# A change to a kernel

A Trainium2 kernel in raw Bass. Each change is traced through the code before it is run; then its result is given, and at the end why.

## The inputs

From the reference program:

~~~python
kernel_name = 'mk_adaln_d2_jaxref_r8_97fc39'
~~~

The reference program's inputs, by name, type and shape:

~~~text
L0_attn_x: float32 [4, 1024, 128]
L0_attn_norm1_g: float32 [128]
L0_attn_norm1_b: float32 [128]
L0_attn_qkv_w: float32 [384, 128]
L0_attn_proj_w: float32 [128, 128]
L0_attn_proj_b: float32 [128]
L0_attn_norm2_g: float32 [128]
L0_attn_norm2_b: float32 [128]
L0_attn_fc1_w: float32 [512, 128]
L0_attn_fc1_b: float32 [512]
L0_attn_fc2_w: float32 [128, 512]
L0_attn_fc2_b: float32 [128]
L0_ffn_shared_up: float32 [2, 64, 128]
L0_ffn_shared_down: float32 [2, 128, 64]
L0_ffn_routed_up: float32 [16, 64, 128]
L0_ffn_routed_down: float32 [16, 128, 64]
L0_ffn_router_w: float32 [16, 128]
L0_c: float32 [4, 128]
L0_wmod: float32 [128, 768]
L1_attn_ln_gamma: float32 [128]
L1_attn_ln_beta: float32 [128]
L1_attn_Wq: float32 [128, 1024]
L1_attn_Wk: float32 [128, 1024]
L1_attn_Wv: float32 [128, 1024]
L1_attn_Wo: float32 [1024, 128]
L1_ffn_gate_W: float32 [8, 128]
L1_ffn_w1_e: float32 [8, 128, 512]
L1_ffn_w3_e: float32 [8, 128, 512]
L1_ffn_w2_e: float32 [8, 512, 128]
L1_ffn_w1_s: float32 [8, 128, 64]
L1_ffn_w3_s: float32 [8, 128, 64]
L1_ffn_w2_s: float32 [8, 64, 128]
L1_c: float32 [4, 128]
L1_wmod: float32 [128, 768]
~~~

## The kernel

This version passes the check below. Parts that the changes do not touch are left out, as marked.

~~~python
from contextlib import ExitStack
import numpy as np
import concourse.bass as bass
from concourse import mybir
F32 = mybir.dt.float32
F32R = mybir.dt.float32r
BF16 = mybir.dt.bfloat16
ACT = mybir.ActivationFunctionType
ALU = mybir.AluOpType
AX = mybir.AxisListType
B, N, D = 4, 1024, 128
T = N // 128
HALF = 512
NHALF = N // HALF
TPH = T // NHALF
EPS_LN = 1e-5
EPS_ATTN = 1e-6
H0, DH0 = 16, 8
HID = 512
FC = HID // 128
E0, K0, SH0 = 16, 4, 2
CH0 = (E0 + SH0) // 2
H1, DH1 = 16, 64
PAIRS = H1 // 2
E1, K1N, F1 = 8, 2, 512
EX1 = E1 + 1
FCH = F1 // 128
UNITS = FCH * NHALF
WBUF = 2
NEXT = 1
RING = 4
NINV = 4
MODS = 6
GW = 16
NAUX = 32
MROW = 96
KEXACT = MROW + 2
ST_AT, EXP_AT, PV_AT, COPIED_AT, NORM_AT, UNIT_AT = 1, 1, RING, 1, 3, 2
ADD_AT, SUM_AT = 4, 2
MAX_TILES = [([], []), ([], []), ([], [0]), ([1], [2]), ([3], [4]), ([5], [6]), ([7], []), ([], [])]
C_IDENT, C_DIST, C_MASK, C_SLOPE = 0, 128, 256, 384
C_SELB = C_SLOPE + 2 * H1
C_SELD = C_SELB + (CH0 - 1) * 128
C_AUXQ = C_SELD + (EX1 + 1) * 128
C_END = C_AUXQ + N
def split12(x):
    x = x.astype(np.float32)
    c = (x * np.float32(4097)).astype(np.float32)
    hi = (c - (c - x)).astype(np.float32)
    return hi, (x - hi).astype(np.float32)
def cut8(x):
    return (x.astype(np.float32).view(np.uint32) & np.uint32(0xFFFF0000)).view(np.float32)
# ... lines 53 to 84 left out
LN_TAGS = ["a2", "b0", "c0", "c1", "d0"]
TR_TAGS = ["a1", "a2", "b0", "c1", "d0"]
BATCH_SEMS = (
# ... lines 88 to 103 left out
def network(nc, a):
    auxrows = nc.dram_tensor("auxrows", [H1, NAUX, N], F32).ap()
    ctx = ExitStack()
    with ctx:
        def sb(name, shape, dt=F32):
            return ctx.enter_context(nc.sbuf_tensor(name, shape, dt))
        S = {n: ctx.enter_context(nc.semaphore(n)) for n in BATCH_SEMS}
        first, last = S[BATCH_SEMS[0]].num, S[BATCH_SEMS[-1]].num
        assert last - first == len(BATCH_SEMS) - 1
        G = {n: ctx.enter_context(nc.semaphore(n)) for n in
# ... lines 114 to 142 left out
        hT = sb("hT", [128, N])
        A = sb("A", [128, 8, N])
# ... lines 145 to 147 left out
        mv = sb("mv", [128, T, 2])
        veps = sb("veps", [128, T])
        rstd = sb("rstd", [128, T])
        rmax = sb("rmax", [128, 3, T])
        rlog = sb("rlog", [128, T, GW])
        rexp = sb("rexp", [128, T, GW])
        prob = sb("prob", [128, 2, T, GW + 8])
        top8 = sb("top8", [128, T, 8])
        hit = sb("hit", [128, T, GW + 8])
        gate = sb("gate", [128, 3, T, GW])
        gparts = sb("gparts", [128, T, 3 * GW], BF16)
        grows = sb("grows", [128, N], BF16)
        whead = [sb(f"whead{s}", [128, 3 * DH1]) for s in range(2)]
        Ka = [sb(f"Ka{s}", [128, N], F32R) for s in range(2)]
        Kb = [sb(f"Kb{s}", [128, N], F32R) for s in range(2)]
        Qa = [sb(f"Qa{s}", [128, N], F32R) for s in range(2)]
        Qb = [sb(f"Qb{s}", [128, N], F32R) for s in range(2)]
        V1 = [sb(f"V1{s}", [128, T, DH1]) for s in range(2)]
        ones = sb("ones", [128, DH1])
        sinv = [sb(f"sinv{s}", [128, HALF]) for s in range(2)]
        pfull = sb("pfull", [128, RING, N])
        R = sb("R", [128, 6, N], F32R)
        opair = sb("opair", [128, N])
        spair = sb("spair", [128, N])
        small = opair[:, 0:256].rearrange("p (a b) -> p a b", b=128)
        mhalf = sb("mhalf", [128, NHALF, T])
        mneg = sb("mneg", [128, T])
        mparts = sb("mparts", [128, T, 2], BF16)
        wex = [sb(f"wex{i}", [128, 3 * F1]) for i in range(WBUF)]
        P = ctx.enter_context(nc.psum_tensor("P", [128, 8, HALF], F32))
        def tok_(t):
            return t.rearrange("p (t d) -> p t d", d=D)
# ... lines 180 to 192 left out
        def banks(i, n=2, rows=slice(0, 128)):
            return P[rows, i:i + n, :].rearrange("p a b -> p (a b)")
        def tiles(i):
            return P[:, i:i + 2, :].rearrange("p a (t d) -> p (a t) d", d=D)
        def half(t, i):
            return t[:, i * HALF:(i + 1) * HALF]
        def tok(t):
            return t.rearrange("p (t d) -> p t d", d=D)
        def over(v, shape):
            return v.unsqueeze(1).to_broadcast(shape)
        def col(v, n):
            return v.unsqueeze(2).to_broadcast([128, T, n])
        vpsum = P[:, 5, :].rearrange("p (t d) -> p t d", d=DH1)
        def bank_t(i, t):
            return P[:, i + t // TPH, (t % TPH) * D:(t % TPH + 1) * D]
        def end_batch(e, b):
            e.drain().then_inc(G["batch_ended"], 1)
            v = e.snap(b + 2) if not isinstance(b, int) else b + 2
            e.wait_ge(G["batch_open"], v)
            e.sem_inc(G["passed"], 1)
        block = ctx.enter_context(nc.Block())
        NLOAD = 11
        NSET, NPOOL = 2, 7
        @block.sync
        def _(sp):
            sp.dma_start(cT[:, :, :], a["cT"]).then_inc(G["modw_in"], 16)
            sp.dma_start(modb[:, :, :].rearrange("p a b -> p (a b)"), a["wmod"]).then_inc(G["modw_in"], 16)
            def load_rows(b):
                sp.dma_start(A[:, 5, :].rearrange("p (t d) -> p t d", d=D), a["x"][b]).then_inc(S["next_in"], 16)
            def load_mods(b):
                sp.dma_start(modnext, a["modrows"].rearrange("b (m d) -> b m d", d=D)[b, 0:2].partition_broadcast(128)).then_inc(S["next_mod"], 16)
# ... lines 224 to 237 left out
            def meet(v):
                sp.wait_ge(G["batch_ended"], v)
                sp.sem_inc(G["passed"], 1)
                sp.sem_clear(range(first, last + 1))
                sp.drain().then_inc(G["batch_open"], 1)
            sp.wait_ge(G["aux_kept"], 16)
            sp.wait_ge(G["modT_copied"], 7)
            sp.wait_ge(G["set_done"], NSET)
            sp.wait_ge(G["pool_set"], NPOOL)
            sp.wait_ge(S["next_in"], 16)
            sp.wait_ge(S["next_mod"], 16)
            meet(4)
            with sp.Fori(0, B) as b:
                v = sp.snap(b * 16 + 16)
                sp.wait_ge(G["x_out"], v)
                sp.sem_inc(G["passed"], 1)
                sp.dma_start(x[:, :, :], a["x"][b]).then_inc(S["x_in"], 16)
                sp.dma_start(modb[:, :, :], a["modrows"].rearrange("b (m d) -> b m d", d=D)[b].partition_broadcast(128)).then_inc(S["mod_in"], 16)
                def load_head(g, s):
                    sp.dma_start(whead[s][:, :], a["whead"][g]).then_inc(S[f"wh_in{s}"], 16)
                def load_aux(g, s):
                    sp.dma_start(Ka[s][64:96, :].bitcast(F32), auxrows[g]).then_inc(S[f"aux_in{s}"], 16)
                load_head(0, 0)
                load_head(1, 1)
                load_aux(0, 0)
                load_aux(1, 1)
                for e in range(WBUF):
                    sp.dma_start(wex[e][:, :], a["wex"][e]).then_inc(S[f"w1_in{e}"], 16)
                with sp.Fori(0, PAIRS - 1) as p:
                    va, vb = sp.snap(2 * p + 1), sp.snap(2 * p + 2)
                    ua, ub = sp.snap(2 * T * p + T + ST_AT), sp.snap(2 * T * p + 2 * T + ST_AT)
                    sp.wait_ge(S["v_mm"], va)
                    sp.sem_inc(G["passed"], 1)
                    load_head(2 * p + 2, 0)
                    sp.wait_ge(S["st_mm"], ua)
                    sp.sem_inc(G["passed"], 1)
                    load_aux(2 * p + 2, 0)
                    sp.wait_ge(S["v_mm"], vb)
                    sp.sem_inc(G["passed"], 1)
                    load_head(2 * p + 3, 1)
                    sp.wait_ge(S["st_mm"], ub)
                    sp.sem_inc(G["passed"], 1)
                    load_aux(2 * p + 3, 1)
                sp.wait_ge(S["o1_mm"], T)
                load_rows((b + 1) % B)
                load_mods((b + 1) % B)
                with sp.Fori(0, (EX1 - 1) // WBUF - 1) as r:
                    vs = [sp.snap(3 * (r * WBUF + i + 1)) for i in range(WBUF)]
                    for i in range(WBUF):
                        sp.wait_ge(S["w_low"], vs[i])
                        sp.sem_inc(G["passed"], 1)
                        sp.dma_start(wex[i][:, :], a["wex"][(r + 1) * WBUF + i]).then_inc(S[f"w1_in{i}"], 16)
# ... lines 290 to 302 left out
        def _(pool):
# ... lines 304 to 311 left out
            def front_root(r, nth):
                pool.wait_ge(S["f_eps"], 2 * r + nth)
                pool.tensor_tensor(rstd[:, 0:2], veps[:, 0:2], halfneg[:, 0:2], ALU.pow).then_inc(S["f_rstd"], 1)
# ... lines 315 to 323 left out
            with pool.Fori(0, B) as b:
                def scale(out, w, m, sem):
                    pool.tensor_tensor(out, w, over(modb[:, m, :], list(w.shape)), ALU.mult).then_inc(S[sem], 1)
# ... lines 327 to 329 left out
                def inverse_root(tag):
                    for i in range(NHALF):
                        ts = slice(i * TPH, (i + 1) * TPH)
                        pool.wait_ge(S["ln_eps"], NHALF * LN_TAGS.index(tag) + i + 1)
                        pool.tensor_tensor(rstd[:, ts], veps[:, ts], halfneg[:, ts], ALU.pow).then_inc(S["ln_rstd"], 1)
# ... lines 335 to 338 left out
                def add_head(s, n):
                    for j in range(1, T):
                        k = T * n + j
                        pool.wait_ge(S["exp_done"], k + 1 + EXP_AT)
                        if j == 1:
                            pool.wait_ge(S["sum_mm"], n - 1 + SUM_AT)
                            pool.tensor_tensor(psum8[s][:, :], pfull[:, 0, :], pfull[:, 1, :], ALU.add).then_inc(S["p_added"], 1)
                        else:
                            pool.wait_ge(S["p_added"], (T - 1) * n + j - 1 + ADD_AT)
                            pool.tensor_tensor(psum8[s][:, :], psum8[s][:, :], pfull[:, j % RING, :], ALU.add).then_inc(S["p_added"], 1)
                pool.sem_inc(S["p_added"], ADD_AT)
                pool.sem_inc(S["sum_mm"], SUM_AT)
# ... lines 351 to 354 left out
                def low_weights(n, q, m):
                    pool.wait_ge(S["w_high"], 3 * n + m + 1)
                    cols = slice(m * F1, (m + 1) * F1)
                    pool.tensor_tensor(wl[q][:, cols], wex[q][:, cols], wh[q][:, cols].bitcast(F32), ALU.subtract).then_inc(S["w_low"], 1)
                def expert(n, q, r=None):
                    for u in range(UNITS):
                        i = u % 2
                        if r is not None and u in (2, 6):
                            front_root(r, 1 if u == 2 else 2)
                        pool.wait_ge(S["silu_done"], n * UNITS + u + 1 + UNIT_AT)
                        if u == 0:
                            pool.wait_ge(S["gates_in"], n * NHALF + NHALF)
                        pool.wait_ge(S["gu_done"], n * UNITS + u - 1 + UNIT_AT)
                        pool.tensor_tensor(half(gsilu, i), half(silu, i), half(gatesb[q], i), ALU.mult).then_inc(S["silu_gated"], 1)
                        if NEXT < u <= NEXT + 3:
                            low_weights(n + 1, 1 - q, u - NEXT - 1)
# ... lines 371 to 379 left out
        def _(dve):
            tens = [128, T, D]
            cst = A[:, 0:5, :].rearrange("p a b -> p (a b)")
            def half_moments(tag, i, src):
                nth = NHALF * LN_TAGS.index(tag) + i
                for t in range(i * TPH, (i + 1) * TPH):
                    dve.bn_stats(stats[:, t, :], src[:, t, :]).then_inc(S["ln_moments"], 1)
                dve.wait_ge(S["ln_moments"], (2 * nth + 1) * TPH)
                for t in range(i * TPH, (i + 1) * TPH):
                    dve.bn_aggr(mv[:, t, :], stats[:, t, :]).then_inc(S["ln_moments"], 1)
                dve.wait_ge(S["ln_moments"], (2 * nth + 2) * TPH)
                ts = slice(i * TPH, (i + 1) * TPH)
                dve.tensor_scalar(veps[:, ts], mv[:, ts, 1], EPS_LN, None, ALU.add).then_inc(S["ln_eps"], 1)
            def half_norm(tag, i, src, dst):
                dve.wait_ge(S["ln_rstd"], NHALF * LN_TAGS.index(tag) + i + 1)
                for t in range(i * TPH, (i + 1) * TPH):
                    dve.tensor_scalar(dst[:, t, :], src[:, t, :], mv[:, t, 0:1], rstd[:, t:t + 1],
                                      ALU.subtract, ALU.mult).then_inc(S["ln_norm"], 1)
            def residual(dst, bank, src, i, sem):
                ts = slice(i * TPH, (i + 1) * TPH)
                dve.tensor_tensor(dst[:, ts, :], P[:, bank + i, :].rearrange("p (t d) -> p t d", d=D), src[:, ts, :], ALU.add).then_inc(S[sem], 1)
                dve.wait_ge(S[sem], i + 1)
            def hT_half(tag, bank, scale, bias):
                dve.wait_ge(S["turned"], NHALF * TR_TAGS.index(tag) + 1)
                dve.tensor_scalar(half(hT, 0), P[:, bank, :], scale, bias, ALU.mult, ALU.add).then_inc(S["hT_dve"], 1)
            def router(tag, n, k, bank, bank2, table, factor):
                logits = P[:, bank, 0:T * n].rearrange("p (t e) -> p t e", e=n)
# ... lines 407 to 441 left out
            def moments(src, r, nth):
                dve.sem_inc(G["passed"], 1)
                for i in range(2):
                    dve.bn_stats(stats[:, i, :], src[:, 2 * r + i, :]).then_inc(S["f_moments"], 1)
                dve.wait_ge(S["f_moments"], 8 * r + 4 * nth - 2)
                dve.sem_inc(G["passed"], 1)
                for i in range(2):
                    dve.bn_aggr(mv[:, i, :], stats[:, i, :]).then_inc(S["f_moments"], 1)
                dve.wait_ge(S["f_moments"], 8 * r + 4 * nth)
                dve.tensor_scalar(veps[:, 0:2], mv[:, 0:2, 1], EPS_LN, None, ALU.add).then_inc(S["f_eps"], 1)
            def scaled(dst, src, r, nth, sem):
                dve.wait_ge(S["f_rstd"], 2 * r + nth)
                for i in range(2):
                    dve.tensor_scalar(dst[:, 2 * r + i, :], src[:, 2 * r + i, :], mv[:, i, 0:1], rstd[:, i:i + 1],
                                      ALU.subtract, ALU.mult).then_inc(S[sem], 1)
# ... lines 457 to 473 left out
            def first_moments(src, nth):
                for t in range(T):
                    dve.bn_stats(stats[:, t, :], src[:, t, :]).then_inc(S["f_moments"], 1)
                dve.wait_ge(S["f_moments"], (2 * nth - 1) * T)
                for t in range(T):
                    dve.bn_aggr(mv[:, t, :], stats[:, t, :]).then_inc(S["f_moments"], 1)
                dve.wait_ge(S["f_moments"], 2 * nth * T)
                dve.tensor_scalar(veps[:, :], mv[:, :, 1], EPS_LN, None, ALU.add).then_inc(S["f_eps"], 1)
            def first_norm(dst, src, nth, sem):
                dve.wait_ge(S["f_rstd"], nth)
                for t in range(T):
                    dve.tensor_scalar(dst[:, t, :], src[:, t, :], mv[:, t, 0:1], rstd[:, t:t + 1],
                                      ALU.subtract, ALU.mult).then_inc(S[sem], 1)
# ... lines 487 to 538 left out
            with dve.Fori(0, B) as b:
# ... lines 540 to 572 left out
                for i in range(NHALF):
                    dve.wait_ge(S["proj_mm"], (i + 1) * TPH)
                    residual(x1, 4, h, i, "x1_done")
                    half_moments("a2", i, x1)
# ... lines 577 to 587 left out
                for i in range(NHALF):
                    dve.wait_ge(S["fc2_mm"], (i + 1) * TPH)
                    residual(x, 4, x, i, "xa_done")
                    half_moments("b0", i, x)
# ... lines 592 to 607 left out
                for i in range(NHALF):
                    half_norm("c0", i, x, xn)
                    ts = slice(i * TPH, (i + 1) * TPH)
                    part = [128, TPH, D]
                    dve.wait_ge(S["ln_norm"], LN_TAGS.index("c0") * T + (i + 1) * TPH)
                    dve.tensor_tensor(h[:, ts, :], xn[:, ts, :], over(modb[:, MODS + 1, :], part), ALU.mult).then_inc(S["modulated"], 1)
                    dve.wait_ge(S["modulated"], 2 * i + 1)
# ... lines 615 to 620 left out
                def invert(s, n, c):
                    if c == 0:
                        dve.wait_ge(S["s_copied"], n + 1)
                    cols = slice(c * HALF // NINV, (c + 1) * HALF // NINV)
                    dve.reciprocal(sinv[s][:, cols], sinv[s][:, cols]).then_inc(S["s_inv"], 1)
                def normed(s, n, p):
                    dve.wait_ge(S["s_inv"], (n + 1) * NINV)
                    dve.wait_ge(S["o_copied"], n + 1 + COPIED_AT)
                    for i in range(NHALF):
                        rows = slice(64 * i, 64 * i + 64)
                        dve.tensor_tensor(half(A[64 * s:64 * s + 64, p, :], i), ohead[s][rows, :], sinv[s][rows, :], ALU.mult).then_inc(S["o_norm"], 1)
                def prep(s, n, done=None, pair=None):
                    dve.wait_ge(S["st_mm"], T * (n - 1) + ST_AT if not (isinstance(n, int) and n == 0) else ST_AT)
                    dve.wait_ge(S["q_hi"], n + 1)
                    dve.tensor_tensor(Qb[s][0:64, :], banks(6, 2, slice(0, 64)), Qa[s][0:64, :].bitcast(F32), ALU.subtract).then_inc(S["q_lo"], 1)
                    dve.wait_ge(S["k_hi"], n + 1)
                    dve.tensor_tensor(Kb[s][64:128, :], banks(6, 2, slice(64, 128)), Ka[s][0:64, :].bitcast(F32), ALU.subtract).then_inc(S["k_lo"], 1)
                    for t in range(T):
                        for i in range(NHALF):
                            dve.wait_ge(S["max_mm"], (n * T + t) * NHALF + i + 1)
                            dve.tensor_reduce(mhalf[:, i, t:t + 1], P[:, 6 + i, :], AX.X, ALU.max, negate=True).then_inc(S["max_red"], 1)
                    dve.wait_ge(S["max_red"], (n + 1) * T * NHALF)
                    dve.tensor_tensor(mneg[:, :], mhalf[:, 0, :], mhalf[:, 1, :], ALU.min).then_inc(S["max_both"], 1)
# ... lines 644 to 661 left out
                for i in range(NHALF):
                    dve.wait_ge(S["o1_mm"], (i + 1) * TPH)
                    residual(x, 0, x, i, "xc_done")
                    half_moments("d0", i, x)
# ... lines 666 to 670 left out
                def low_unit(c, i):
                    dve.wait_ge(S["gu_high"], c + 1)
                    dve.wait_ge(S["downd_mm"], c - 1 + UNIT_AT)
                    dve.tensor_tensor(half(gul, i), half(gu, i), half(guh, i).bitcast(F32), ALU.subtract).then_inc(S["gu_low"], 1)
                def expert(n, r=None, parts=()):
                    for u in range(UNITS):
                        c, i = n * UNITS + u, u % 2
                        for at, part in parts:
                            if at == u:
                                front(r, part)
                        if not (isinstance(c, int) and c == 0):
                            low_unit(c - 1, 1 - i)
                        dve.wait_ge(S["w3_mm"], c + 1)
                        dve.wait_ge(S["silu_gated"], c + 1 + UNIT_AT)
                        dve.wait_ge(S["gu_low"], c - 1 + UNIT_AT)
                        dve.tensor_tensor(half(gu, i), P[:, 4 + i, :], half(gsilu, i), ALU.mult).then_inc(S["gu_done"], 1)
                dve.wait_ge(S["hT_high"], 1)
                dve.tensor_tensor(hTl[:, :], hT[:, :], hTh[:, :].bitcast(F32), ALU.subtract).then_inc(S["hT_low"], 1)
                dve.sem_inc(S["gu_done"], UNIT_AT)
                dve.sem_inc(S["gu_low"], UNIT_AT)
# ... lines 691 to 701 left out
        def _(act):
# ... lines 703 to 705 left out
            def hT_half(tag, bank, scale, bias):
                act.wait_ge(S["vec_copied"], 1)
                act.wait_ge(S["turned"], NHALF * TR_TAGS.index(tag) + 2)
                act.activation(half(hT, 1), P[:, bank + 1, :], ACT.Identity, bias=bias, scale=scale).then_inc(S["hT_act"], 1)
            act.wait_ge(G["set_done"], NSET)
            act.wait_ge(G["pool_set"], NPOOL)
            end_batch(act, -1)
            with act.Fori(0, B) as b:
# ... lines 714 to 718 left out
                act.wait_ge(S["o0_turned"], 2)
                act.activation(half(A[:, 7, :], 1), P[:, 7, :], ACT.Copy).then_inc(S["o0_done_a"], 1)
                hT_half("a2", 0, vecs[:, 2:3], vecs[:, 3:4])
                for u in range(FC * NHALF):
                    c, i = u // NHALF, u % NHALF
                    act.wait_ge(S["fc1_mm"], u + 1)
                    act.activation(half(A[:, c, :], i), P[:, 2 + u % 2, :], ACT.Gelu, bias=vecs[:, 4 + c:5 + c]).then_inc(S["fc1_act"], 1)
                hT_half("b0", 6, modv[:, 4:5], modv[:, 3:4])
                act.wait_ge(S["rb_sub"], 1)
                act.activation(rexp[:, :, 0:E0], rlog[:, :, 0:E0], ACT.Exp).then_inc(S["rb_exp"], 1)
                for u in range(CH0 * NHALF):
                    act.wait_ge(S["up_mm"], u + 1)
                    if u >= 4:
                        if u - 4 < NHALF:
                            act.wait_ge(S["downb_mm"], u - 4 + 1)
                        else:
                            act.wait_ge(S["up_gated"], u - 4 - NHALF + 1)
                    act.activation(A[:, (u % 4) // 2, (u % 2) * HALF:(u % 2 + 1) * HALF], P[:, 2 + u % 3, :], ACT.Gelu).then_inc(S["up_act"], 1)
                hT_half("c1", 6, vecs[:, 4 + FC:5 + FC], vecs[:, 5 + FC:6 + FC])
                def values(s, n):
                    act.wait_ge(S["v_mm"], n + 1)
                    act.wait_ge(S["pv_done"], PV_AT if isinstance(n, int) and n == 0 else T * (n - 1) + PV_AT)
                    act.activation(V1[s][:, :, :], vpsum, ACT.Copy).then_inc(S["v_in"], 1)
                def q_high(s, n):
                    act.wait_ge(S["st_mm"], ST_AT if isinstance(n, int) and n == 0 else T * (n - 1) + ST_AT)
                    act.wait_ge(S["qk_mm"], n + 1)
                    act.activation(Qa[s][0:64, :], banks(6, 2, slice(0, 64)), ACT.Copy).then_inc(S["q_hi"], 1)
                def k_high(s, n):
                    act.activation(Ka[s][0:64, :], banks(6, 2, slice(64, 128)), ACT.Copy).then_inc(S["k_hi"], 1)
                def q_again(s, n):
                    act.wait_ge(S["q_hi"], n + 1)
                    act.activation(Qb[s][64:128, :], Qa[s][0:64, :].bitcast(F32), ACT.Copy).then_inc(S["q_dup"], 1)
                def k_again(s, n):
                    act.wait_ge(S["k_hi"], n + 1)
                    act.activation(Kb[s][0:64, :], Ka[s][0:64, :].bitcast(F32), ACT.Copy).then_inc(S["k_dup"], 1)
                def sums(s, n):
                    act.wait_ge(S["sum_mm"], n + 1 + SUM_AT)
                    act.wait_ge(S["o_norm"], 2 * n - 2 + NORM_AT)
                    act.activation(sinv[s][:, :], P[:, 5, :], ACT.Copy).then_inc(S["s_copied"], 1)
                def maxima(s, n):
                    act.wait_ge(S["m_row"], n + 1)
                    act.activation(Qa[s][MROW:MROW + 2, :], banks(6, 2, slice(0, 2)), ACT.Copy).then_inc(S["m_in"], 1)
                def exps(k, j, n):
                    act.wait_ge(S["st_mm"], k + 1 + ST_AT)
                    act.wait_ge(S["pv_done"], k + 1 - RING + PV_AT)
                    if j % T >= RING:
                        act.wait_ge(S["p_added"], (T - 1) * n + max(j % T - RING, 1) + ADD_AT)
                    else:
                        act.wait_ge(S["p_added"], (T - 1) * (n - 1) + j % T + RING + ADD_AT)
                    act.activation(pfull[:, j % RING, :], banks(2 * (j % 2)), ACT.Exp, scale=DH1 ** -0.5).then_inc(S["exp_done"], 1)
                def outputs(s, n):
                    act.wait_ge(S["pv_done"], (n + 1) * T + PV_AT)
                    act.wait_ge(S["o_norm"], 2 * n - 2 + NORM_AT)
                    act.activation(ohead[s], P[:, 4, :], ACT.Copy).then_inc(S["o_copied"], 1)
                def pair(p, is_first, is_last):
                    for j in range(2 * T):
                        k, s, jj = 2 * T * p + j, j // T, j % T
                        n = 2 * p + s
                        ahead = not (is_last and s == 1)
                        behind = not (is_first and s == 0)
                        if ahead and jj == 0:
                            q_high(1 - s, n + 1)
                        if ahead and jj == T - 1:
                            maxima(1 - s, n + 1)
                            values(1 - s, n + 1)
                        if jj < T - 1:
                            exps(k + 1, jj + 1, n)
                        elif ahead:
                            exps(k + 1, 0, n + 1)
                        if ahead and jj == 0:
                            k_high(1 - s, n + 1)
                        if behind and jj == 0:
                            outputs(1 - s, n - 1)
                        if ahead and jj == 1:
                            q_again(1 - s, n + 1)
                        if ahead and jj == 2:
                            k_again(1 - s, n + 1)
                        if behind and jj == 3:
                            sums(1 - s, n - 1)
                act.sem_inc(S["exp_done"], EXP_AT)
                act.sem_inc(S["o_copied"], COPIED_AT)
                act.wait_ge(S["hT_act"], TR_TAGS.index("c1") + 1)
                q_high(0, 0)
                k_high(0, 0)
                values(0, 0)
                q_again(0, 0)
                k_again(0, 0)
                maxima(0, 0)
                exps(0, 0, 0)
                pair(0, True, False)
                with act.Fori(1, PAIRS - 1) as p:
                    pair(p, False, False)
                pair(PAIRS - 1, False, True)
                outputs(1, H1 - 1)
                sums(1, H1 - 1)
                hT_half("d0", 6, modv[:, MODS + 4:MODS + 5], modv[:, MODS + 3:MODS + 4])
                act.wait_ge(S["rd_sub"], 1)
                act.activation(rexp[:, :, 0:E1], rlog[:, :, 0:E1], ACT.Exp).then_inc(S["rd_exp"], 1)
                act.wait_ge(S["hT_dve"], len(TR_TAGS))
                act.wait_ge(S["hT_act"], len(TR_TAGS))
                act.activation(hTh[:, :], hT[:, :], ACT.Copy).then_inc(S["hT_high"], 1)
                def high_weights(n, q, m, loads):
                    act.wait_ge(S[f"w1_in{q}"], loads)
                    cols = slice(m * F1, (m + 1) * F1)
                    act.activation(wh[q][:, cols], wex[q][:, cols], ACT.Copy).then_inc(S["w_high"], 1)
                def gates(n, q):
                    for i in range(NHALF):
                        act.wait_ge(S["bcd_mm"], n * NHALF + i + 1)
                        act.activation(half(gatesb[q], i), P[:, 6 + i, :], ACT.Copy).then_inc(S["gates_in"], 1)
                def high_unit(c, i):
                    act.wait_ge(S["gu_done"], c + 1 + UNIT_AT)
                    act.wait_ge(S["downd_mm"], c - 1 + UNIT_AT)
                    act.activation(half(guh, i), half(gu, i), ACT.Copy).then_inc(S["gu_high"], 1)
                def expert(n, q, loads):
                    for u in range(UNITS):
                        c, i = n * UNITS + u, u % 2
                        act.wait_ge(S["w1_mm"], c + 1)
                        act.wait_ge(S["silu_gated"], c - 1 + UNIT_AT)
                        act.activation(half(silu, i), P[:, 2 + i, :], ACT.Silu).then_inc(S["silu_done"], 1)
                        if NEXT <= u < NEXT + 3:
                            high_weights(n + 1, 1 - q, u - NEXT, loads)
                        if not (isinstance(c, int) and c == 0):
                            high_unit(c - 1, 1 - i)
                        if u == UNITS - 2:
                            gates(n + 1, 1 - q)
# ... lines 844 to 854 left out
        def _(pe):
# ... lines 856 to 869 left out
            def turn(tag, bank):
                for t in range(T):
                    if tag in LN_TAGS:
                        pe.wait_ge(S["ln_norm"], LN_TAGS.index(tag) * T + t + 1)
                    tr = pe.transpose(bank_t(bank, t), xn[:, t, :], identf[:, :])
                    if t % TPH == TPH - 1:
                        tr.then_inc(S["turned"], 1)
                pe.wait_ge(S["hT_dve"], TR_TAGS.index(tag) + 1)
                pe.wait_ge(S["hT_act"], TR_TAGS.index(tag) + 1)
            def tile(t_, t):
                return t_[:, t * 128:(t + 1) * 128]
            def route(tag, n, w, bank):
                for t in range(T):
                    mm = pe.matmul(P[:, bank, t * n:(t + 1) * n], tile(hT, t), w, start=True, stop=True)
                mm.then_inc(S[f"{tag}_mm"], 1)
            def turn_gates(tag, bank):
                pe.wait_ge(S[f"{tag}_lo"], 1)
                rows = P[0:3 * GW, bank, :].bitcast(BF16)
                for t in range(T):
                    tr = pe.transpose(rows[:, t * 128:(t + 1) * 128], gparts[:, t, :], identb[:, :])
                tr.then_inc(S[f"{tag}_turned"], 1)
            def zero(bank):
                pe.matmul(P[:, bank, :], zerob[:, 0:128], zerob[:, :], start=True, stop=False)
            def close(bank):
                return pe.matmul(P[:, bank, :], zerob[:, 0:128], zerob[:, :], start=False, stop=True)
            pe.wait_ge(G["weights_in"], 16 * NLOAD)
            end_batch(pe, -1)
            with pe.Fori(0, B) as b:
                turn("a1", 0)
                for t in range(T):
                    pe.matmul(P[:, 2 + t // 2, (t % 2) * 2 * D:(t % 2 + 1) * 2 * D], tile(hT, t), wqkv0[:, D:3 * D],
                              start=True, stop=True).then_inc(S["k0_mm"], 1)
                for i in range(NHALF):
                    pe.matmul(P[:, i, :], wqkv0[:, 0:D], half(hT, i), start=True, stop=True).then_inc(S["q0_mm"], 1)
                pe.wait_ge(S["v0_copied"], 1)
                pe.wait_ge(S["k0_done"], 1)
# ... lines 906 to 917 left out
                for t in range(T):
                    pe.matmul(bank_t(0, t), tile(A[:, 0, :], t), small[:, 0, :], start=True, stop=True).then_inc(S["num_mm"], 1)
                for i in range(NHALF):
                    pe.wait_ge(S["o0_tok"], i + 1)
# ... lines 922 to 924 left out
                for t in range(T):
                    pe.wait_ge(S["o0_done" if t < TPH else "o0_done_a"], 1)
                    pe.matmul(bank_t(4, t), tile(A[:, 7, :], t), wproj[:, :], start=True, stop=True).then_inc(S["proj_mm"], 1)
                turn("a2", 0)
                for u in range(FC * NHALF):
                    c, i = u // NHALF, u % NHALF
                    if u >= 2:
                        pe.wait_ge(S["fc1_act"], u - 1)
                    pe.matmul(P[:, 2 + u % 2, :], wfc1[:, c * 128:(c + 1) * 128], half(hT, i), start=True, stop=True).then_inc(S["fc1_mm"], 1)
                pe.wait_ge(S["fc1_act"], FC * NHALF)
                pe.wait_ge(S["wfc2_scaled"], 1)
# ... lines 936 to 944 left out
                def up(u):
                    if u >= 3:
                        pe.wait_ge(S["up_act"], u - 2)
                    pe.matmul(P[:, 2 + u % 3, :], wup[:, u // NHALF, :], half(hT, u % 2), start=True, stop=True).then_inc(S["up_mm"], 1)
                def spread(u):
                    if u - NHALF >= 2:
                        pe.wait_ge(S["up_gated"], u - NHALF - 1)
                    pe.matmul(P[:, 5 + u % 2, :], selb[:, u // NHALF - 1, :], half(grows, u % 2), start=True, stop=True).then_inc(S["bcb_mm"], 1)
                def down(u):
                    if u < NHALF:
                        pe.wait_ge(S["up_act"], u + 1)
                    else:
                        pe.wait_ge(S["up_gated"], u - NHALF + 1)
                    f = A[:, (0 if u < NHALF else 2) + (u % 4) // 2, (u % 2) * HALF:(u % 2 + 1) * HALF]
                    for t in range(TPH):
                        mm = pe.matmul(bank_t(0, u % 2 * TPH + t), tile(f, t), wdowns[:, u // NHALF, :],
                                       start=False, stop=False)
                    mm.then_inc(S["downb_mm"], 1)
# ... lines 963 to 967 left out
                turn_gates("rb", 7)
                pe.wait_ge(S["rb_rows"], 1)
                spread(2)
                for u in range(2, CH0 * NHALF):
                    if u + 1 < CH0 * NHALF:
                        up(u + 1)
                        spread(u + 1)
                    down(u)
                    if u == CH0 * NHALF - 2:
                        close(0).then_inc(S["downb_end"], 1)
                close(1).then_inc(S["downb_end"], 1)
                turn("c1", 6)
                def project_v(s, n):
                    pe.wait_ge(S[f"wh_in{s}"], 8 * (n - s) + 16)
                    if not isinstance(n, int) or n > 1:
                        pe.wait_ge(S["s_copied"], n - 1)
                    for t in range(T):
                        mm = pe.matmul(P[:, 5, t * DH1:(t + 1) * DH1], tile(hT, t), whead[s][:, 2 * DH1:3 * DH1], start=True, stop=True)
                    mm.then_inc(S["v_mm"], 1)
                def project_qk(s, n):
                    pe.wait_ge(S[f"wh_in{s}"], 8 * (n - s) + 16)
                    if not isinstance(n, int) or n > 0:
                        pe.wait_ge(S["m_in"], n)
                    for i in range(NHALF):
                        mm = pe.matmul(P[:, 6 + i, :], whead[s][:, 0:2 * DH1], half(hT, i), start=True, stop=True)
                    mm.then_inc(S["qk_mm"], 1)
                def near(out, n, parts, stop):
                    for part in range(parts):
                        mm = pe.matmul(out, distr[:, :], diagr[:, 2 * n + part, :], start=False, stop=(stop and part == parts - 1))
                    return mm
                def max_tile(s, n, t):
                    if t == 0:
                        pe.wait_ge(S[f"aux_in{s}"], 8 * (n - s) + 16)
                        pe.wait_ge(S["k_lo"], n + 1)
                    for i in range(NHALF):
                        if t > 0:
                            pe.wait_ge(S["max_red"], (n * T + t) * NHALF + i - 1)
                        mine = i == t // TPH
                        mm = pe.matmul(P[:, 6 + i, :], tile(Qa[s][0:MROW, :], t), half(Ka[s][0:MROW, :], i), start=True, stop=not mine)
                        if mine:
                            mm = near(P[:, 6 + i, (t % TPH) * 128:(t % TPH + 1) * 128], n, 1, True)
                        mm.then_inc(S["max_mm"], 1)
                def turn_max(n):
                    pe.wait_ge(S["m_mid"], n + 1)
                    for t in range(T):
                        mm = pe.matmul(P[0:2, 6 + t // TPH, (t % TPH) * 128:(t % TPH + 1) * 128], mparts[:, t, :], identb[:, :], start=True, stop=True)
                    mm.then_inc(S["m_row"], 1)
                def scores(k, j, s, n):
                    if j == 0:
                        pe.wait_ge(S["m_in"], n + 1)
                        pe.wait_ge(S["q_dup"], n + 1)
                        pe.wait_ge(S["k_dup"], n + 1)
                    if not isinstance(k, int) or k > 0:
                        pe.wait_ge(S["exp_done"], k - 1 + EXP_AT)
                    bank = 2 * (j % 2)
                    for i in (1 - j // TPH, j // TPH):
                        pe.matmul(P[:, bank + i, :], tile(Ka[s][0:KEXACT, :], j), half(Qa[s][0:KEXACT, :], i), start=True, stop=False)
                        if i == j // TPH:
                            near(P[:, bank + i, (j % TPH) * 128:(j % TPH + 1) * 128], n, 2, False)
                        mm = pe.matmul(P[:, bank + i, :], tile(Kb[s], j), half(Qb[s], i), start=False, stop=True)
                    mm.then_inc(S["st_mm"], 1)
                def weigh(k, j, s, n):
                    pe.wait_ge(S["exp_done"], k + 1 + EXP_AT)
                    if j == 0:
                        pe.wait_ge(S["v_in"], n + 1)
                        pe.wait_ge(S["o_copied"], n + COPIED_AT)
                    for i in range(NHALF):
                        mm = pe.matmul(P[64 * i:64 * i + 64, 4, :], V1[s][:, j, :], half(pfull[:, j % RING, :], i), start=(j == 0), stop=(j == T - 1))
                    mm.then_inc(S["pv_done"], 1)
                def sum_head(s, n):
                    pe.wait_ge(S["p_added"], (T - 1) * (n + 1) + ADD_AT)
                    pe.wait_ge(S["v_in"], n + 2 if not (isinstance(n, int) and n == H1 - 1) else H1)
                    for i in range(NHALF):
                        mm = pe.matmul(P[64 * i:64 * i + 64, 5, :], ones[:, :], half(psum8[s], i), start=True, stop=True)
                    mm.then_inc(S["sum_mm"], 1)
                def pair(p, is_first, is_last):
                    for j in range(2 * T):
                        k, s, jj = 2 * T * p + j, j // T, j % T
                        n = 2 * p + s
                        ahead = not (is_last and s == 1)
                        behind = not (is_first and s == 0)
                        before, after = MAX_TILES[jj]
                        if ahead and jj == 0:
                            project_qk(1 - s, n + 1)
                        if ahead:
                            for t in before:
                                max_tile(1 - s, n + 1, t)
                        if jj < T - 1:
                            scores(k + 1, jj + 1, s, n)
                        if ahead:
                            for t in after:
                                max_tile(1 - s, n + 1, t)
                        if jj == 0 and behind:
                            weigh(k - 2, T - 2, 1 - s, n - 1)
                            weigh(k - 1, T - 1, 1 - s, n - 1)
                        elif jj % 2 == 0 and jj > 0:
                            weigh(k - 2, jj - 2, s, n)
                            weigh(k - 1, jj - 1, s, n)
                        if jj == 3 and behind:
                            sum_head(1 - s, n - 1)
                        if ahead and jj == T - 1:
                            turn_max(n + 1)
                            project_v(1 - s, n + 1)
                            scores(k + 1, 0, 1 - s, n + 1)
                pe.sem_inc(S["st_mm"], ST_AT)
                pe.sem_inc(S["pv_done"], PV_AT)
                project_qk(0, 0)
                project_v(0, 0)
                for t in range(T):
                    max_tile(0, 0, t)
                turn_max(0)
                scores(0, 0, 0, 0)
                pair(0, True, False)
                with pe.Fori(1, PAIRS - 1) as p:
                    pair(p, False, False)
                pair(PAIRS - 1, False, True)
                for j in (T - 2, T - 1):
                    weigh(T * (H1 - 1) + j, j, 1, H1 - 1)
                sum_head(1, H1 - 1)
                pe.wait_ge(S["wo_scaled"], 1)
                for t in range(T):
                    pe.wait_ge(S["o_norm"], 2 * H1 - 1 + t * NHALF // T + NORM_AT)
                    for c in range(PAIRS):
                        mm = pe.matmul(bank_t(0, t), tile(A[:, c, :], t), wos[:, c, :], start=(c == 0), stop=(c == PAIRS - 1))
                    mm.then_inc(S["o1_mm"], 1)
                turn("d0", 6)
                route("rd", E1, wgate[:, :], 2)
                zero(0)
                zero(1)
                turn_gates("rd", 3)
                pe.wait_ge(S["rd_rows"], 1)
                def spread_gate(n):
                    for i in range(NHALF):
                        if not isinstance(n, int) or n > 0:
                            pe.wait_ge(S["gates_in"], n * NHALF - NHALF + i + 1)
                        pe.matmul(P[:, 6 + i, :], seld[:, n, :], half(grows, i), start=True, stop=True).then_inc(S["bcd_mm"], 1)
                def parts(out, q, lo, high, low, starts, stops):
                    cols = slice(lo, lo + 128)
                    pe.matmul(out, wh[q][:, cols], high, start=starts, stop=False)
                    pe.matmul(out, wl[q][:, cols], high, start=False, stop=False)
                    return pe.matmul(out, wh[q][:, cols], low, start=False, stop=stops)
                def down_unit(c, q, u):
                    i = u % 2
                    pe.wait_ge(S["gu_low"], c + 1 + UNIT_AT)
                    parts(P[:, i, :], q, 2 * F1 + u // NHALF * 128, half(guh, i), half(gul, i), False, False).then_inc(S["downd_mm"], 1)
                def expert(n, q):
                    pe.wait_ge(S["w_low"], 3 * n + 3)
                    for u in range(UNITS):
                        c, f, i = n * UNITS + u, u // NHALF * 128, u % 2
                        pe.wait_ge(S["silu_done"], c - 1 + UNIT_AT)
                        parts(P[:, 2 + i, :], q, f, half(hTh, i), half(hTl, i), True, True).then_inc(S["w1_mm"], 1)
                        pe.wait_ge(S["gu_done"], c - 1 + UNIT_AT)
                        parts(P[:, 4 + i, :], q, F1 + f, half(hTh, i), half(hTl, i), True, True).then_inc(S["w3_mm"], 1)
                        if u >= 2:
                            down_unit(c - 2, q, u - 2)
# ... lines 1123 to 1142 left out
def kernel(**inputs):
# ... lines 1144 to 1149 left out
    def heads(w):
        return w.reshape(D, H1, DH1).transpose(1, 0, 2)
# ... lines 1152 to 1175 left out
    a = {n: nc.dram_tensor(f"in_{n}", v.shape, F32, kind="ExternalInput").ap() for n, v in arrays.items()}
    a["out"] = nc.dram_tensor("out_x", [B, 128, T, D], F32, kind="ExternalOutput").ap()
    a["modrows"] = nc.dram_tensor("modrows", [B, 2 * MODS * D], F32).ap()
# ... lines 1179 to 1182 left out
~~~

## The check

Each version is built for the chip and then run in the instruction-level simulator with its race detector on. The run must end, and the outputs must be finite and agree with the reference within bounds. A version can fail by a data race, a semaphore race, a deadlock, NaN or inf, wrong values, a read of memory that it has not written, or a refusal by the build. The simulator fills memory that was never written with NaN and refuses most reads of bytes that still belong to an earlier tile. The race detector takes semaphore waits and drains, with what follows from them, as order. Queue order serves between TensorE's matmuls and transposes, except in the row-tile case below; on another engine it does not order a compute instruction's write after an earlier compute instruction's read, whatever the distance. It also counts as data races, when nothing orders them, two engines on one PSUM bank and 32-partition quadrant, reads included; two matmuls from different row tiles of one tiling mode into one bank and quadrant; and two Pool instructions in which different Q7 cores both read or both write the same 16 partitions, the cores being counted from each operand's start partition. A wait on an engine's compute instruction covers its earlier compute instructions. Most reads of SBUF or PSUM bytes last written under another tensor's name are refused, padding included.

## Change 1, to the kernel above

~~~diff
--- before.py
+++ after.py
@@ -157,12 +157,13 @@
         gate = sb("gate", [128, 3, T, GW])
         gparts = sb("gparts", [128, T, 3 * GW], BF16)
         grows = sb("grows", [128, N], BF16)
-        whead = [sb(f"whead{s}", [128, 3 * DH1]) for s in range(2)]
+        wpair = sb("wpair", [128, 2, 3 * DH1])
+        whead = [wpair[:, s, :] for s in range(2)]
         Ka = [sb(f"Ka{s}", [128, N], F32R) for s in range(2)]
         Kb = [sb(f"Kb{s}", [128, N], F32R) for s in range(2)]
         Qa = [sb(f"Qa{s}", [128, N], F32R) for s in range(2)]
         Qb = [sb(f"Qb{s}", [128, N], F32R) for s in range(2)]
-        V1 = [sb(f"V1{s}", [128, T, DH1]) for s in range(2)]
+        V1 = sb("V1", [128, T, 2, DH1])
         ones = sb("ones", [128, DH1])
         sinv = [sb(f"sinv{s}", [128, HALF]) for s in range(2)]
         pfull = sb("pfull", [128, RING, N])
@@ -202,7 +203,7 @@
             return v.unsqueeze(1).to_broadcast(shape)
         def col(v, n):
             return v.unsqueeze(2).to_broadcast([128, T, n])
-        vpsum = P[:, 5, :].rearrange("p (t d) -> p t d", d=DH1)
+        vpsum = P[:, 5, :].rearrange("p (t s d) -> p t s d", s=2, d=DH1)
         def bank_t(i, t):
             return P[:, i + t // TPH, (t % TPH) * D:(t % TPH + 1) * D]
         def end_batch(e, b):
@@ -254,7 +255,7 @@
                 sp.dma_start(x[:, :, :], a["x"][b]).then_inc(S["x_in"], 16)
                 sp.dma_start(modb[:, :, :], a["modrows"].rearrange("b (m d) -> b m d", d=D)[b].partition_broadcast(128)).then_inc(S["mod_in"], 16)
                 def load_head(g, s):
-                    sp.dma_start(whead[s][:, :], a["whead"][g]).then_inc(S[f"wh_in{s}"], 16)
+                    sp.dma_start(whead[s], a["whead"][g]).then_inc(S[f"wh_in{s}"], 16)
                 def load_aux(g, s):
                     sp.dma_start(Ka[s][64:96, :].bitcast(F32), auxrows[g]).then_inc(S[f"aux_in{s}"], 16)
                 load_head(0, 0)
@@ -264,17 +265,17 @@
                 for e in range(WBUF):
                     sp.dma_start(wex[e][:, :], a["wex"][e]).then_inc(S[f"w1_in{e}"], 16)
                 with sp.Fori(0, PAIRS - 1) as p:
-                    va, vb = sp.snap(2 * p + 1), sp.snap(2 * p + 2)
+                    vb = sp.snap(2 * p + 2)
                     ua, ub = sp.snap(2 * T * p + T + ST_AT), sp.snap(2 * T * p + 2 * T + ST_AT)
-                    sp.wait_ge(S["v_mm"], va)
+                    sp.wait_ge(S["v_mm"], vb)
                     sp.sem_inc(G["passed"], 1)
                     load_head(2 * p + 2, 0)
+                    sp.wait_ge(S["qk_mm"], vb)
+                    sp.sem_inc(G["passed"], 1)
+                    load_head(2 * p + 3, 1)
                     sp.wait_ge(S["st_mm"], ua)
                     sp.sem_inc(G["passed"], 1)
                     load_aux(2 * p + 2, 0)
-                    sp.wait_ge(S["v_mm"], vb)
-                    sp.sem_inc(G["passed"], 1)
-                    load_head(2 * p + 3, 1)
                     sp.wait_ge(S["st_mm"], ub)
                     sp.sem_inc(G["passed"], 1)
                     load_aux(2 * p + 3, 1)
@@ -735,10 +736,11 @@
                             act.wait_ge(S["up_gated"], u - 4 - NHALF + 1)
                     act.activation(A[:, (u % 4) // 2, (u % 2) * HALF:(u % 2 + 1) * HALF], P[:, 2 + u % 3, :], ACT.Gelu).then_inc(S["up_act"], 1)
                 hT_half("c1", 6, vecs[:, 4 + FC:5 + FC], vecs[:, 5 + FC:6 + FC])
-                def values(s, n):
-                    act.wait_ge(S["v_mm"], n + 1)
-                    act.wait_ge(S["pv_done"], PV_AT if isinstance(n, int) and n == 0 else T * (n - 1) + PV_AT)
-                    act.activation(V1[s][:, :, :], vpsum, ACT.Copy).then_inc(S["v_in"], 1)
+                def values(p, r):
+                    act.wait_ge(S["v_mm"], 2 * p + r + 1)
+                    if not isinstance(p, int) or p > 0:
+                        act.wait_ge(S["pv_done"], T * (2 * p - 1) + (r + 1) * TPH + PV_AT)
+                    act.activation(V1[:, r * TPH:(r + 1) * TPH, :, :], vpsum, ACT.Copy).then_inc(S["v_in"], 1)
                 def q_high(s, n):
                     act.wait_ge(S["st_mm"], ST_AT if isinstance(n, int) and n == 0 else T * (n - 1) + ST_AT)
                     act.wait_ge(S["qk_mm"], n + 1)
@@ -780,7 +782,8 @@
                             q_high(1 - s, n + 1)
                         if ahead and jj == T - 1:
                             maxima(1 - s, n + 1)
-                            values(1 - s, n + 1)
+                            if s == 1:
+                                values(p + 1, 0)
                         if jj < T - 1:
                             exps(k + 1, jj + 1, n)
                         elif ahead:
@@ -791,6 +794,8 @@
                             outputs(1 - s, n - 1)
                         if ahead and jj == 1:
                             q_again(1 - s, n + 1)
+                        if jj == 1 and s == 0 and not is_first:
+                            values(p, 1)
                         if ahead and jj == 2:
                             k_again(1 - s, n + 1)
                         if behind and jj == 3:
@@ -801,6 +806,7 @@
                 q_high(0, 0)
                 k_high(0, 0)
                 values(0, 0)
+                values(0, 1)
                 q_again(0, 0)
                 k_again(0, 0)
                 maxima(0, 0)
@@ -977,19 +983,23 @@
                         close(0).then_inc(S["downb_end"], 1)
                 close(1).then_inc(S["downb_end"], 1)
                 turn("c1", 6)
-                def project_v(s, n):
-                    pe.wait_ge(S[f"wh_in{s}"], 8 * (n - s) + 16)
-                    if not isinstance(n, int) or n > 1:
-                        pe.wait_ge(S["s_copied"], n - 1)
-                    for t in range(T):
-                        mm = pe.matmul(P[:, 5, t * DH1:(t + 1) * DH1], tile(hT, t), whead[s][:, 2 * DH1:3 * DH1], start=True, stop=True)
+                def project_v(p, r):
+                    if r == 0:
+                        pe.wait_ge(S["wh_in0"], 16 * p + 16)
+                        pe.wait_ge(S["wh_in1"], 16 * p + 16)
+                        if not isinstance(p, int) or p > 0:
+                            pe.wait_ge(S["s_copied"], 2 * p - 1)
+                    else:
+                        pe.wait_ge(S["v_in"], 2 * p + 1)
+                    for t in range(TPH):
+                        mm = pe.matmul(P[:, 5, t * D:(t + 1) * D], tile(hT, r * TPH + t), wpair[:, :, 2 * DH1:3 * DH1], start=True, stop=True)
                     mm.then_inc(S["v_mm"], 1)
                 def project_qk(s, n):
                     pe.wait_ge(S[f"wh_in{s}"], 8 * (n - s) + 16)
                     if not isinstance(n, int) or n > 0:
                         pe.wait_ge(S["m_in"], n)
                     for i in range(NHALF):
-                        mm = pe.matmul(P[:, 6 + i, :], whead[s][:, 0:2 * DH1], half(hT, i), start=True, stop=True)
+                        mm = pe.matmul(P[:, 6 + i, :], wpair[:, s, 0:2 * DH1], half(hT, i), start=True, stop=True)
                     mm.then_inc(S["qk_mm"], 1)
                 def near(out, n, parts, stop):
                     for part in range(parts):
@@ -1026,17 +1036,18 @@
                             near(P[:, bank + i, (j % TPH) * 128:(j % TPH + 1) * 128], n, 2, False)
                         mm = pe.matmul(P[:, bank + i, :], tile(Kb[s], j), half(Qb[s], i), start=False, stop=True)
                     mm.then_inc(S["st_mm"], 1)
-                def weigh(k, j, s, n):
+                def weigh(k, j, s, n, p):
                     pe.wait_ge(S["exp_done"], k + 1 + EXP_AT)
+                    if j % TPH == 0:
+                        pe.wait_ge(S["v_in"], 2 * p + j // TPH + 1)
                     if j == 0:
-                        pe.wait_ge(S["v_in"], n + 1)
                         pe.wait_ge(S["o_copied"], n + COPIED_AT)
                     for i in range(NHALF):
-                        mm = pe.matmul(P[64 * i:64 * i + 64, 4, :], V1[s][:, j, :], half(pfull[:, j % RING, :], i), start=(j == 0), stop=(j == T - 1))
+                        mm = pe.matmul(P[64 * i:64 * i + 64, 4, :], V1[:, j, s, :], half(pfull[:, j % RING, :], i), start=(j == 0), stop=(j == T - 1))
                     mm.then_inc(S["pv_done"], 1)
-                def sum_head(s, n):
+                def sum_head(s, n, p):
                     pe.wait_ge(S["p_added"], (T - 1) * (n + 1) + ADD_AT)
-                    pe.wait_ge(S["v_in"], n + 2 if not (isinstance(n, int) and n == H1 - 1) else H1)
+                    pe.wait_ge(S["v_in"], 2 * p + 2)
                     for i in range(NHALF):
                         mm = pe.matmul(P[64 * i:64 * i + 64, 5, :], ones[:, :], half(psum8[s], i), start=True, stop=True)
                     mm.then_inc(S["sum_mm"], 1)
@@ -1058,21 +1069,25 @@
                             for t in after:
                                 max_tile(1 - s, n + 1, t)
                         if jj == 0 and behind:
-                            weigh(k - 2, T - 2, 1 - s, n - 1)
-                            weigh(k - 1, T - 1, 1 - s, n - 1)
+                            weigh(k - 2, T - 2, 1 - s, n - 1, p)
+                            weigh(k - 1, T - 1, 1 - s, n - 1, p)
                         elif jj % 2 == 0 and jj > 0:
-                            weigh(k - 2, jj - 2, s, n)
-                            weigh(k - 1, jj - 1, s, n)
+                            weigh(k - 2, jj - 2, s, n, p)
+                            weigh(k - 1, jj - 1, s, n, p)
+                        if jj == 1 and s == 0 and not is_first:
+                            project_v(p, 1)
                         if jj == 3 and behind:
-                            sum_head(1 - s, n - 1)
+                            sum_head(1 - s, n - 1, p)
                         if ahead and jj == T - 1:
                             turn_max(n + 1)
-                            project_v(1 - s, n + 1)
+                            if s == 1:
+                                project_v(p + 1, 0)
                             scores(k + 1, 0, 1 - s, n + 1)
                 pe.sem_inc(S["st_mm"], ST_AT)
                 pe.sem_inc(S["pv_done"], PV_AT)
                 project_qk(0, 0)
                 project_v(0, 0)
+                project_v(0, 1)
                 for t in range(T):
                     max_tile(0, 0, t)
                 turn_max(0)
@@ -1082,8 +1097,8 @@
                     pair(p, False, False)
                 pair(PAIRS - 1, False, True)
                 for j in (T - 2, T - 1):
-                    weigh(T * (H1 - 1) + j, j, 1, H1 - 1)
-                sum_head(1, H1 - 1)
+                    weigh(T * (H1 - 1) + j, j, 1, H1 - 1, PAIRS - 1)
+                sum_head(1, H1 - 1, PAIRS - 1)
                 pe.wait_ge(S["wo_scaled"], 1)
                 for t in range(T):
                     pe.wait_ge(S["o_norm"], 2 * H1 - 1 + t * NHALF // T + NORM_AT)
~~~

### Trace

1. Hunks in order.
 - Allocation: `whead0/whead1` become views of one `wpair` [128, 2, 192]. Two `V1` tensors [128, 8, 64] become one `V1` [128, 8, 2, 64]. The byte totals are equal.
 - `vpsum`: bank 5 is seen as [128, 4, 2, 64].
 - SP: `load_head` takes the view. The head loads wait on `v_mm` at `vb` and `qk_mm` at `vb`, ahead of the aux loads.
 - ACT: `values(p, r)` touches `v_mm`, `pv_done`, `v_in`, and is called at jj 7 of s 1, at jj 1 of s 0, and twice in the prologue.
 - PE: `project_v(p, r)` works on bank 5. `project_qk` reads `wpair`. `weigh` and `sum_head` have new `v_in` counts. The calls move likewise.

2. Shapes. `project_v` writes `P[:, 5, t*128:(t+1)*128]`, t 0..3, which is 512 fp32, exactly one bank. The moving operand `wpair[:, :, 128:192]` is 2 x 64 = 128 elements per partition, in the order s, then d. The output is a flat 128 columns, so column s*64+d holds head s. `vpsum` splits these as (t, s=2, d=64), and the destination `V1[:, 4r:4r+4, :, :]` is [128, 4, 2, 64], the same. `weigh` reads `V1[:, j, s, :]`, 64 adjacent elements, token tile j = 4r+t from `tile(hT, r * TPH + t)`. The values land where they are read. Dim 0 alone carries partitions, as the Trainium skill's SBUF page demands; the later steps of 192 and 1 stay within the row of 384. The printed lines do not show whether the builder objects to a 3-D moving operand beside a 2-D output; the element counts agree.

3. Counts of `v_mm` and `v_in`. The prologue issues (0,0) and (0,1), giving 1 and 2. Pair 0 skips jj 1 through `not is_first`, then at s 1, jj 7 issues (1,0), giving 3. Pair 1 issues (1,1) at jj 1, giving 4. In pair 7, (7,1) gives 16, and nothing follows since `ahead` is false at s 1. `values(p, r)` waits `2*p + r + 1` and is called at the same places. Each semaphore has one engine incrementing it, in order, so no wait can be met by a foreign increment.

4. Prologue: can PE and ACT lock? PE runs `project_qk(0,0)`, `project_v(0,0)`, then waits `v_in` 1. ACT runs `q_high` (`st_mm` 1 from `sem_inc`, `qk_mm` 1), `k_high`, `values(0,0)` on `v_mm` 1. That raises `v_in` to 1, PE issues (0,1), and ACT copies it. `wh_in1` >= 16 comes from `load_head(1, 1)`, issued before the SP loop. No cycle.

5. Are weights overwritten too early? `load_head(2p+2, 0)` waits `v_mm` 2p+2, the end of `project_v(p,1)`. That PE instruction follows `project_qk(0,2p)` and `project_v(p,0)`, and a wait covers earlier PE work. `load_head(2p+3, 1)` additionally needs `project_qk(1,2p+1)`: it waits `qk_mm` 2p+2, exactly that increment. In pair 0 it matters, because (0,1) precedes `project_qk(1,1)`; the second wait holds it.

6. Are they loaded in time? For p=0, `load_head(2,0)` follows `v_mm` 2 in the prologue, and `load_head(3,1)` follows jj 0 of pair 0. `project_qk(0,2)` is at s 1, jj 0, with `wh_in0` >= 32. `project_v(1,0)` at s 1, jj 7 needs both at 32. SP next waits `st_mm` 9 (all scores of head 0, issued by jj 6), before `max_tile(0,2,0)` at s 1, jj 2. Then `st_mm` 17, issued by s 1, jj 6, lets aux 3 load before pair 1's jj 2. In pair 1 SP waits `v_mm` 4, issued at jj 1, before heads 4 and 5 are wanted. Last trip p=6 loads 14 and 15. Each wh semaphore has only one load in flight, since the next is issued after PE consumed the last, so the DMA page's shared-count hazard does not arise.

7. V1 overwrite. `values(1,0)` waits `pv_done` 8*1+4+4 = 16, which is 12 weighs: head 0 and tiles 0..3 of head 1. It writes tiles 0..3 of both heads, all consumed. `values(1,1)` waits 20, 16 weighs, and writes tiles 4..7, all consumed. The offset `PV_AT` 4 is counted in both.

8. Do those waits complete? Tile 3 of head 1 is weighed at PE s 1, jj 4, long before ACT's jj 7. Tiles 6 and 7 are weighed at pair 1, jj 0, needing exps issued by ACT's preceding jj 6. ACT reaches `values(1,1)` after `exps(18, 2)`; PE issues `scores(18)` before `project_v(1,1)` at jj 1. That score waits `exp_done` 18, `exps(16)`, which ACT issues after `values(1,0)` without needing (1,1). The `v_in` 3 that PE awaits is already on its way. No ring forms here.

9. V1 reads. `weigh` waits `2*p + j//TPH + 1` at j 0 and 4. Pair 1: j 0 at jj 2 waits 3, j 4 at jj 6 waits 4, and `values(1,1)` was at ACT jj 1. The trailing weighs of tiles 6, 7 pass the next p but take no wait, because 6 % 4 and 7 % 4 are nonzero. Head 15's tail likewise. Its values were awaited at its own j 4 in PE order.

10. Bank 5 reuse, the densest place. `project_v(1,0)` waits `s_copied` 1, the sums of head 0. `project_v(1,1)` waits `v_in` 3. `sum_head(1, 1, 1)` waits `v_in` 4, so both value copies are out of the bank.
 Next, `sum_head(0, 2, 1)` at s 1, jj 3 waits `v_in` 4 again, already met. Previously a value copy stood between the two sums. Can it overwrite head 1's sums while ACT's `sums(1,1)` reads them? It also waits `p_added` 7*3+4 = 25, the last add of head 2. Pool's last add waits `exp_done` for j 7 of head 2. ACT issues that at pair 1, s 0, jj 6, after `sums(1, 1)` at jj 3. A wait on an engine's compute instruction covers its earlier compute instructions, so the chain ACT to Pool to PE orders the read first. The final `sum_head(1, 15, 7)` has the same chain through `p_added` 116 for the sums of head 14.

11. Does `sum_head(1, 2p-1)` stall anything by waiting 2p+2? `values(p,1)` sits at ACT jj 1 and its PE source at jj 1, ahead of jj 3. `exps` at jj 0..3 needs adds of head 2p-1, which need only `sum_mm` from heads up to 2p-3. That runs free.

12. Other uses. Left-out lines (aliases, lines 180 to 192) might name these buffers; not printed, not guessed. `P` bank 5 in the prologue has the same first writer as before, after `turn("c1", 6)`.

13. Weighing. No printed fault remains. The riskiest new access is PE's write of bank 5 in `sum_head(0, 2p)` against ACT's `sums`, closed by `pe.wait_ge(S["p_added"], (T - 1) * (n + 1) + ADD_AT)` through Pool's `exp_done` wait. The residue is builder acceptance of the strided moving operand. The forecast is a pass.

Verdict before the run: it passes the check (chance of passing: 86 in 100).

### Result

The version passed the check.

## Why change 1 passed

A near version failed with a data race:

~~~text
RaceCondition: Single-core race (core 0)
READ(wpair) without proper synchronization with prior op WRITE(wpair) that updates wh_in1 to 32, but this READ only waited on wh_in1 >= 16. The prior op is SDMA packets on HWDGE queue of SP (qSPDynamicHW) engines 0,1,2,3,4,5,6,7,8,9,10,11,12,13,14,15 (#27 on engine 0).
Prior Instruction I-132 :  SP DMACopy out=[dt.float32@wpair_set+192:[[384, 128], [1, 192]], R64[SP_bcreg0_lo:SP_bcreg0_hi]] in=[dt.float32@in_whead_set:R[SP_tmp_130][[192, 128], [1, 192]], R64[SP_bcreg0_lo:SP_bcreg0_hi]] queue=qSPDynamicHW mode=Copy oob_is_err=True cce_op=AluOpType.bypass single_packet=False ant_dge_precooked=True  update:S[wh_in1]+=16
[cut]
~~~

From that version to this one:

~~~diff
--- before.py
+++ after.py
@@ -271,4 +271,6 @@
                     sp.sem_inc(G["passed"], 1)
                     load_head(2 * p + 2, 0)
+                    sp.wait_ge(S["qk_mm"], vb)
+                    sp.sem_inc(G["passed"], 1)
                     load_head(2 * p + 3, 1)
                     sp.wait_ge(S["st_mm"], ua)
~~~

The easiest break was the reload of the second half of `wpair`. The prologue now runs `project_v(0, 0)` and `project_v(0, 1)` before `project_qk(1, 1)`, so `v_mm` 2 no longer says that head 1's query and key columns have been read. In the first trip `vb` is 2; `sp.wait_ge(S["qk_mm"], vb)` lets `load_head(3, 1)` start only after `project_qk(0, 0)` and `project_qk(1, 1)`. In later pairs `project_qk(1, 2p+1)` at jj 0 precedes `project_v(p, 1)` at jj 1, so `v_mm` alone would cover it.

The near version lacks that wait and the `passed` increment. I-132 writes `wpair` at +192, slot 1, and takes `wh_in1` to 32: the first trip's `load_head(3, 1)`. The racing read waited only for `wh_in1 >= 16`. The part of the message shown does not name it; by elimination it is `project_qk(1, 1)`, whose count is 8*(1-1)+16, since both `project_v(0, r)` are covered by `v_mm` 2.

The deciding rule is the check's: a wait on an engine's compute instruction covers its earlier compute instructions, so the wait must name an increment at or after the last reader. Bank 5 also holds: `p_added` 25 reaches back through `exps(23)` to `sums(1, 1)`.

On a chip. No chip run of this version is shown, and a pass in the simulator leaves that open.

The trace in hindsight. Step 5 decided it: it names `qk_mm` 2p+2 and pair 0 as the trip where it matters, the lines and trip of the near version's race. Step 11 is false in "`exps` at jj 0..3 needs adds of head 2p-1, which need only `sum_mm` from heads up to 2p-3". At jj 3 `exps` takes tile 4 and waits 7*2p+1+4, the first add of head 2p, which needs sums through head 2p-2. That sum is issued in the previous pair, so the closing still holds. The pass settles step 2's doubt over the builder taking the strided moving operand. Step 12 left aliases open; the simulator met no fault there.

To carry over. When one projection is merged to serve two heads and moved earlier, recheck each buffer reload against every remaining reader in the first trip; a wait on the moved reader may no longer cover the others.
